# A change to a kernel

A Trainium2 kernel in raw Bass. Each change is traced through the code before it is run; then its result is given, and at the end why.

## The inputs

From the reference program:

~~~python
kernel_name = 'mk_flamingo_gated_d2_seqx_r4_040c79'
~~~

The reference program's inputs, by name, type and shape:

~~~text
x: float32 [2, 1024, 256]
ctx_768: float32 [2, 154, 192]
g_xattn: float32 [2]
g_ffn: float32 [2]
L0_xattn_Wq: float32 [256, 1024]
L0_xattn_Wk: float32 [192, 1024]
L0_xattn_Wv: float32 [192, 1024]
L0_xattn_Wo: float32 [1024, 256]
L0_xattn_bo: float32 [256]
L0_ffn_W1: float32 [8, 256, 1024]
L0_ffn_b1: float32 [8, 1024]
L0_ffn_W2: float32 [8, 512, 256]
L0_ffn_b2: float32 [8, 256]
L0_ffn_Wr: float32 [256, 8]
L0_ffn_br: float32 [8]
L1_xattn_Wq: float32 [256, 1024]
L1_xattn_Wk: float32 [192, 1024]
L1_xattn_Wv: float32 [192, 1024]
L1_xattn_Wout: float32 [1024, 256]
L1_xattn_bout: float32 [256]
L1_ffn_cn_w1: float32 [256, 256]
L1_ffn_cn_b1: float32 [256]
L1_ffn_cn_w2: float32 [256, 128]
L1_ffn_cn_b2: float32 [128]
L1_ffn_cn_w3: float32 [128, 64]
L1_ffn_cn_b3: float32 [64]
L1_ffn_cn_w4: float32 [64, 1]
L1_ffn_cn_b4: float32 [1]
L1_ffn_gc_w1: float32 [256, 128]
L1_ffn_gc_b1: float32 [128]
L1_ffn_gc_w2: float32 [128, 64]
L1_ffn_gc_b2: float32 [64]
L1_ffn_gc_w3: float32 [64, 1]
L1_ffn_gc_b3: float32 [1]
L1_ffn_adaptive_range: float32 [1]
~~~

## The kernel

This version passes the check below. Parts that the changes do not touch are left out, as marked.

~~~python
from contextlib import ExitStack
import numpy as np
import concourse.bass as bass
from concourse import mybir
F32 = mybir.dt.float32
F32R = mybir.dt.float32r
U32 = mybir.dt.uint32
ALU = mybir.AluOpType
ACT = mybir.ActivationFunctionType
AX = mybir.AxisListType
P = 128
EPS = 1e-5
# ... lines 13 to 29 left out
def flamingo(nc, t_in, out):
    B, S, D = t_in["x"].shape
    T = B * S
    NT = T // P
# ... lines 34 to 51 left out
    TOP = 2
    EARLY, MIDDLE = NT // 2, NT - 3
    SLOTS = (TOP * T + E * (P - 1)) // P
    RING = 3
    assert SLOTS % RING == 0
    with ExitStack() as ctx:
        def sb(name, shape, dt=F32):
            return ctx.enter_context(nc.sbuf_tensor(name, shape, dt))
        sems = {}
        def sem(name):
            if name not in sems:
                sems[name] = ctx.enter_context(nc.semaphore(name))
            return sems[name]
        banks = ctx.enter_context(nc.psum_tensor("banks", [P, 8, 512], F32))
# ... lines 66 to 85 left out
        before = sb("before", [P, P])
# ... lines 87 to 114 left out
            def part(self, n, pattern="p n -> p n", rows=P, dt=F32, **dims):
                view = self.buffer[0:rows, self.at:self.at + n]
                self.at += n
                if dt != F32:
                    view = view.bitcast(dt)
                return view.rearrange(pattern, **dims) if dims else view
        A_SIZE = 2 * NC * 308 + 2 * NC * 3 * P + 6 * 640 + 4 * NC * P
        L1_AT = RING * DK * H2 + E * D
# ... lines 123 to 153 left out
        probs1 = reg_a.part(2 * 640, "p (r j n) -> p r j n", r=2, j=2)
        probs_row = probs1.rearrange("p r j n -> p r (j n)")
# ... lines 156 to 189 left out
        actT_high, actT_low = split_parts(2 * H, actT_high=[P, RING, HK, P], actT_low=[P, RING, HK, P])
        Wq_high, = split_parts(NC * 2 * 2 * P + 10 * PAIR, Wq_high=[P, DK, INNER])
        Wq0_low, o0T_low = split_parts(4 * INNER, Wq0_low=[P, DK, INNER], o0T_low=[P, NC, PAIR])
        reg_b = Region("region_b", 8704)
        Wk = reg_b.part(2 * INNER, "p (k n) -> p k n", rows=CK, k=2)
        Wv = reg_b.part(2 * INNER, "p (k n) -> p k n", rows=CK, k=2)
        Wq = reg_b.part(DK * INNER, "p (k n) -> p k n", k=DK)
        Wo = reg_b.part(NC * D, "p (c n) -> p c n", c=NC)
        reg_b.at = 0
        xn_late = reg_b.part((NT - MIDDLE) * D, "p (t d) -> p t d", d=D)
        reg_b.at = 4 * INNER
        xn_early = reg_b.part(EARLY * D, "p (t d) -> p t d", d=D)
        JU = reg_b.buffer[:, 0:NT * D].rearrange("p (t d) -> p t d", d=D)
        reg_b.at = 0
        a_act = reg_b.part(H, "p (m n) -> p m n", m=HK)
        act_sum = reg_b.part(H, "p (m n) -> p m n", m=HK)
        reg_b.part(2 * RING * H)
        xg = reg_b.part(RING * D, "p (r d) -> p r d", r=RING)
        xgT = reg_b.part(RING * D, "p (r k n) -> p r k n", r=RING, k=DK)
        y_slot = reg_b.part(RING * D, "p (r d) -> p r d", r=RING)
        assert reg_b.at <= NC * 2 * 2 * P + 10 * PAIR
# ... lines 211 to 214 left out
        reg_b.at = 2 * INNER
        in_row = reg_b.part(TOP * NT * P // 2, "p (q m) -> p q m", dt=F16, q=TOP * NT)
        assert reg_b.at <= 4 * INNER
        reg_b.at = 6 * INNER
        numbered = reg_b.part(TOP * NT * SLOTS // 2, "p (q j) -> p q j", dt=F16, q=TOP * NT)
        in_tile = reg_b.part(TOP * NT * SLOTS, "p (q j) -> p q j", q=TOP * NT)
        reg_b.at = 6 * INNER + NC * D
# ... lines 222 to 228 stand in the diff
        at = [0]
        def late(n, pattern="p n -> p n", rows=P, **dims):
            view = w1_region[0:rows, at[0]:at[0] + n]
            at[0] += n
# ... lines 233 to 252 left out
        y_pair = late(4 * D, "p (r i d) -> p r i d", r=2, i=2)
# ... lines 254 to 268 left out
        top_at = sb("top_at", [P, NT, 8], U32)
        top_atf = sb("top_atf", [P, NT, TOP])
        chosen = sb("chosen", [P, TOP, NT, E])
        either = sb("either", [P, NT, E])
        totals = sb("totals", [P, NT, E])
        upto = sb("upto", [P, NT, E])
        place = sb("place", [P, NT, E])
# ... lines 276 to 282 stand in the diff
        tiles_end = sb("tiles_end", [P, E])
        tiles_base = sb("tiles_base", [P, E])
        iota_e = sb("iota_e", [P, E])
        iota_t = sb("iota_t", [P, NT])
        slot_part = sb("slot_part", [P, 2, TOP, NT])
        slot_low = sb("slot_low", [P, TOP, NT], U32)
        token_of = sb("token_of", [P, SLOTS], U32)
        token_now = sb("token_now", [P, RING], U32)
        owner_cmp = xT.ap().rearrange("p k n -> p (k n)")[0:1, 0:SLOTS * E].rearrange("p (s e) -> p s e", s=SLOTS)
# ... lines 292 to 298 stand in the diff
        sums = sb("sums", [P, 2, 4])
        recip = sb("recip", [P, 2, 4])
        scores = banks[:, 0:4, :].rearrange("p (r u) n -> p r u n", r=2)
# ... lines 302 to 324 left out
        def load_bias(eng, layer):
            bo = ("bo", "bout")[layer]
            eng.dma_start(gated_bo[:], t_in[f"L{layer}_xattn_{bo}"].partition_broadcast(P)).then_inc(sem("bo_in"), 16)
# ... lines 328 to 367 left out
        def dve_kv(dve, L, units):
            for n in units:
# ... lines 370 to 374 left out
                elif kind == "v":
                    high, low = V0[a]
                    dve.wait_ge(sem("kv_high"), n + 1)
                    last = dve.tensor_tensor(whole_values(low, half), bank.rearrange("p (c i n) -> p c i n", c=4, i=2),
                                             whole_values(high, half).bitcast(F32), ALU.subtract)
                else:
                    high, low = V0[a]
                    dve.wait_ge(sem("kv_high"), n + 1)
                    for j in range(4):
                        last = dve.tensor_tensor(rest_values(low, half, j), rest_bank(bank, j),
# ... lines 385 to 507 left out
        def pe_pairs(pe, L):
# ... lines 509 to 533 left out
            def emit(i, first, last, before=None, batch=None, after=None):
# ... lines 535 to 625 left out
            pair_bodies(pe, L, emit)
# ... lines 627 to 652 left out
        def stats_of(dve, t, which, slot=None):
            into = stats[:, t, :] if slot is None else loop_stats[:, slot, :]
            dve.bn_stats(into, tile_of(x, t)).then_inc(sem(f"stats_{which}"), 1)
        def aggregate(dve, t, which, count, signal=True, slot=None):
            if count is not None:
                dve.wait_ge(sem(f"stats_{which}"), count)
            into = mean_var[:, t] if slot is None else moments[:, slot]
            a = dve.bn_aggr(into, stats[:, t, :] if slot is None else loop_stats[:, slot, :])
            if signal:
                a.then_inc(sem(f"var_{which}"), 1)
        def pool_rstd(pool, t, n, which, count, slot=None):
            at = slice(t, t + n) if isinstance(t, int) else bass.ds(t, n)
            source = mean_var[:, at] if slot is None else moments[:, slot:slot + 1]
            pool.wait_ge(sem(f"var_{which}"), count)
            pool.tensor_tensor(mean_var[:, at], source, zero_eps[:, :].unsqueeze(1).broadcast_to([P, n, 2]), ALU.add)\
                .then_inc(sem(f"shift_{which}"), 1)
            pool.wait_ge(sem(f"shift_{which}"), count)
            pool.tensor_tensor(rstd[:, at], mean_var[:, at, 1], minus_half[:, 0:n], ALU.pow)\
                .then_inc(sem(f"rstd_{which}"), 1)
        OUT = NT - 1
        def tile_of(buf, t):
            if isinstance(t, int):
                return buf[:, t, :]
            return buf[:, bass.ds(t, 1), :].rearrange("p a d -> p (a d)")
        def column_of(buf, t):
            return buf[:, t:t + 1] if isinstance(t, int) else buf[:, bass.ds(t, 1)]
        def dve_normalize(dve, t, into):
            dve.tensor_scalar(into[:], tile_of(x, t), column_of(mean_var[:, :, 0], t), column_of(rstd, t),
# ... lines 681 to 687 stand in the diff
            dve.scalar_tensor_tensor(tile_of(x, t), y_pair[:, r, c, :], column_of(w, t), tile_of(x, t),
                                     ALU.mult, ALU.add).then_inc(sem("mixed" if c else "mixed_first"), 1)
        W2_LATE = (5, 6, 7, 8, 0, 1, 2, 3, 4, 9)
        def W2_rest(dve, piece, count):
            dve.wait_ge(sem("W2_high"), count)
            dve.tensor_tensor(tile_of(W2_low_part, piece), tile_of(W2, piece), tile_of(W2_high_part, piece).bitcast(F32),
                              ALU.subtract).then_inc(sem("W2_split"), 1)
        def add_y(dve, L, t, r, y):
            t0 = NT * L.index
            dve.wait_ge(sem("y_ps"), t0 + t + 1)
            dve.wait_ge(sem("xb_ready"), t0 + t + 1)
            dve.scalar_tensor_tensor(tile_of(x, t), y, gates[:, L.index:L.index + 1],
                                     x_biased[:, r, :], ALU.mult, ALU.add).then_inc(sem("y_done"), 1)
# ... lines 701 to 707 left out
        def dve_pairs(dve, L):
            t0, s0, x0, g0 = L.tiles, L.steps, L.pairs, L.groups
            o0 = OUT * L.index
            def mixed_pair(t):
                for n in (t, t + 1):
                    for c in range(TOP):
                        mix(dve, n, n % 2, c)
                for n in (t, t + 1):
                    dve.wait_ge(sem("mixed"), n + 1)
# ... lines 717 to 796 left out
            def emit(i, first, last, before=None, batch=None, after=None):
                for n in range(8):
                    s, t, r, g = 8 * i + n, 2 * i + n // 4, n // 4, n % 4
                    mixing = L is L1 and (not isinstance(t, int) or t + 4 < NT)
                    if g == 2 and mixing:
                        dve.wait_ge(sem("mixed"), t + 5)
# ... lines 803 to 891 left out
        def W2_high_piece(act, piece):
            act.copy(tile_of(W2_high_part, piece), tile_of(W2, piece)).then_inc(sem("W2_high"), 1)
        def act_pairs(act, L):
# ... lines 895 to 914 left out
            def exponentials(n, s):
                act.wait_ge(sem("bias_ready"), s0 + s + 1)
                if L is L0 and not (isinstance(s, int) and s < 2):
                    act.wait_ge(sem("p_norm"), s - 1)
                for u in range(L.hs):
# ... lines 920 to 922 left out
                    else:
                        into, source = probs1[:, n % 2, u, 12 * u:12 * u + KEYS], scores[:, n % 2, u, 0:KEYS]
# ... lines 925 to 927 left out
            def first_layer():
                act.wait_ge(sem("eps_ready"), 1)
                zero = zero_eps[:, 0:1]
                for high, low in V0:
                    for part in (high, low):
                        act.copy(part[:, :, 64:128], zero.unsqueeze(2).broadcast_to([P, NC, 64]))
                        z = act.copy(part[:, :, 192:320], zero.unsqueeze(2).broadcast_to([P, NC, P]))
# ... lines 935 to 945 left out
                act.wait_ge(sem("pads_zero"), 1)
# ... lines 947 to 956 left out
            def second_layer():
                act.wait_ge(sem("ey_ps"), SLOTS)
# ... lines 959 to 962 left out
                act.wait_ge(sem("pads_zero"), 2)
# ... lines 964 to 969 left out
            def emit(i, first, last, before=None, batch=None, after=None):
                for n in range(8):
                    s = 8 * i + n
                    if not (first and n == 0):
                        probsT_high((n - 1) % 8, s - 1)
                    if not (last and n == 7) and not (first and n == 0 and L is L0):
                        exponentials((n + 1) % 8, s + 1)
                    if n < 2:
                        pair_q_high(4 * i + n + 3, n + 2)
                    if n == 5 and not last:
                        x_high(i + 2)
                    if n > 5 and not last:
                        pair_q_high(4 * i + n - 1, n - 6)
                    if n % 2 == 0 and not (first and n in (0, 2)):
                        o_high((n // 2 - 2) % 4, 4 * i + n // 2 - 2)
                    if L is L0 and batch == 1 and not isinstance(i, int) and n in (1, 3, 5):
                        act.wait_ge(sem("w2_in"), 16)
                        W2_high_piece(act, 3 * i + n // 2 - 5)
                    if L is L0 and last and n > 5:
                        act_rows(act, n - 6)
            pair_bodies(act, L, emit)
# ... lines 991 to 1000 left out
            probsT_high(7, STEPS - 1)
            o_high(2, GROUPS - 2)
            act_turn(act, 0)
# ... lines 1004 to 1022 stand in the diff
                pool.wait_ge(sem("y_done"), y_done)
            pool.tensor_tensor(x_biased[:, r, :], tile_of(x, t), gated_bo[:], ALU.add).then_inc(sem("xb_ready"), 1)
        def gate_bias(pool, layer):
            pool.wait_ge(sem("bo_in"), 16 * (layer + 1))
            pool.tensor_tensor(gated_bo[:], gated_bo[:], gates[:, layer:layer + 1].broadcast_to([P, D]), ALU.mult)\
                .then_inc(sem("gbo_ready"), 1)
        def pool_first(pool):
            def emit(i, first, last, before, batch, after):
                for n in range(8):
                    s = 8 * i + n
                    pool.wait_ge(sem("recip_ready"), s + 1)
                    if not (first and n == 0):
                        pool.wait_ge(sem("pt_ps"), s)
                    pr = probs[:, n % 2, :].rearrange("p (j n) -> p j n", j=4)
                    rc = recip[:, n % 2, 0:4].unsqueeze(2)
                    pool.tensor_tensor(normed[:, 0:512].rearrange("p (j n) -> p j n", j=4), pr[:, :, 0:P],
                                       rc.broadcast_to([P, 4, P]), ALU.mult)
                    pool.tensor_tensor(normed[:, 512:640].rearrange("p (j n) -> p j n", j=4), pr[:, :, P:160],
                                       rc.broadcast_to([P, 4, 32]), ALU.mult).then_inc(sem("p_norm"), 1)
                    if first:
                        pool.wait_ge(sem("Wo_high"), 2)
                        pool.wait_ge(sem("kv_ps"), KV0)
                        pool.tensor_tensor(Wo0_low[:, n], Wo[:, n], Wo0_high[:, n].bitcast(F32), ALU.subtract)\
                            .then_inc(sem("Wo_split"), 1)
                    if first and n == 5:
                        pool_rstd(pool, 4, NT - 4, "in", 2)
                    if n in (5, 7):
                        x_and_bias(pool, 0, 2 * i + n // 2 - 2, n // 2 - 2, None if first else 2 * i + n // 2 - 3)
                    if n == 1 and not (first or is_body(i, 1)):
                        pool_rstd(pool, 2 * i - 3, 1, "out", 2 * i - 2, slot=1)
                    if n == 7 and not first:
                        pool_rstd(pool, 2 * i - 2, 1, "out", 2 * i - 1, slot=0)
            pool_rstd(pool, 0, 4, "in", 1)
# ... lines 1056 to 1059 left out
            gate_bias(pool, 0)
            pool.wait_ge(sem("gbo_ready"), 1)
            pair_bodies(pool, L0, emit)
            pool_rstd(pool, NT - 3, 1, "out", NT - 2, slot=1)
            pool_rstd(pool, NT - 2, 2, "out", OUT)
        def pool_pairs(pool):
            t0, s0 = NT, STEPS
# ... lines 1067 to 1091 stand in the diff
            pool_rstd(pool, NT - 3, 1, "out", OUT + NT - 2, slot=1)
            pool_split(pool)
            pool_rstd(pool, NT - 2, 2, "out", 2 * OUT)
        def row_of_tile(t):
# ... lines 1096 to 1102 left out
        def normalized_row(dve, t):
            dve.tensor_scalar(row_of_tile(t), x[:, t, :], mean_var[:, t, 0:1], rstd[:, t:t + 1],
                              ALU.subtract, ALU.mult).then_inc(sem("xe_ready"), 1)
# ... lines 1106 to 1127 left out
        def choose(dve, t0, t1):
            at, n = slice(t0, t1), t1 - t0
            for t in range(t0, t1, 4):
                dve.wait_ge(sem("logit_ps"), t + 4)
                last = dve.tensor_tensor(logits[:, t:t + 4],
                                         logit_bank(t)[:, t * E:(t + 4) * E].rearrange("p (t e) -> p t e", t=4),
                                         br[:, :].unsqueeze(1).broadcast_to([P, 4, E]), ALU.add)
            link(dve, last)
            for t in range(t0, t1):
                last = dve.max(top[:, t, :], logits[:, t, :])
            link(dve, last)
            for t in range(t0, t1):
                last = dve.max_index(top_at[:, t, :], top[:, t, :], logits[:, t, :])
            link(dve, last)
            link(dve, dve.tensor_copy(top_atf[:, at], top_at[:, at, 0:TOP]))
            for c in range(TOP):
                last = dve.tensor_tensor(chosen[:, c, at], iota_e[:].unsqueeze(1).broadcast_to([P, n, E]),
                                         top_atf[:, at, c].unsqueeze(2).broadcast_to([P, n, E]), ALU.is_equal)
            link(dve, last)
            dve.tensor_tensor(either[:, at], chosen[:, 0, at], chosen[:, 1, at], ALU.add)\
                .then_inc(sem("either_ready"), 1)
        route_steps = [0]
        def link(dve, ins):
            route_steps[0] += 1
            ins.then_inc(sem("route_step"), 1)
            dve.wait_ge(sem("route_step"), route_steps[0])
        def pe_routing(pe):
# ... lines 1155 to 1171 left out
            for n in range(TOP * NT):
# ... lines 1173 to 1175 left out
                mm = pe.matmul(banks[:, 6, 0:SLOTS], in_row[:, n, :], numbered[:, n, :], start=(n == 0),
                               stop=(n == TOP * NT - 1))
            mm.then_inc(sem("token_ps"), 1)
            pe_kv1(pe, range(KV1_AFTER_TOKENS, len(KV1_UNITS)))
        def pool_routing(pool):
# ... lines 1181 to 1184 left out
            for to, first, keys in ((0, 2 * P, rest), (rest, 0, KEYS)):
                shifted = pool.tensor_tensor(ctx_shifted[:, :, to:to + keys], ctxT[:, :, first:first + keys],
                                             ctx_third[:].unsqueeze(2).broadcast_to([CK, 2, keys]), ALU.add)
            shifted.then_inc(sem("ctx_shifted"), 1)
# ... lines 1189 to 1195 stand in the diff
            for t in range(NT - 4, NT):
                dve.wait_ge(sem("rstd_out"), min(t + 1, OUT))
                normalized_row(dve, t)
            choose(dve, EARLY, NT - 4)
# ... lines 1200 to 1202 left out
            link(dve, dve.tensor_copy(totals[:], banks[:, 5, 0:NT * E].rearrange("p (t e) -> p t e", t=NT)))
            for e in range(E):
                last = dve.tensor_tensor_scan(upto[:, :, e], ones[:, 0:NT], totals[:, :, e], 0.0, ALU.mult, ALU.add)
            link(dve, last)
            link(dve, dve.tensor_tensor(tiles_cmp[:], upto[:, NT - 1, :].unsqueeze(2).broadcast_to([P, E, NT]),
                                   iota_t[:].unsqueeze(1).broadcast_to([P, E, NT]), ALU.is_gt))
            link(dve, dve.tensor_reduce(tiles_of[:], tiles_cmp[:], AX.X, ALU.add))
            link(dve, dve.tensor_tensor_scan(tiles_end[:], ones[:, 0:E], tiles_of[:], 0.0, ALU.mult, ALU.add))
            link(dve, dve.tensor_tensor(tiles_base[:], tiles_end[:], tiles_of[:], ALU.subtract))
            link(dve, dve.tensor_tensor(place_i[:], upto[:], totals[:], ALU.subtract))
            link(dve, dve.tensor_tensor(place[:], place_i[:], banks[:, 4, 0:NT * E].rearrange("p (t e) -> p t e", t=NT), ALU.add))
            link(dve, dve.scalar_tensor_tensor(place_i[:], tiles_base[:].unsqueeze(1).broadcast_to([P, NT, E]), float(P),
                                          place[:], ALU.mult, ALU.add))
            for c in range(TOP):
                link(dve, dve.tensor_tensor(place[:], chosen[:, c], place_i[:], ALU.mult))
                link(dve, dve.tensor_reduce(slot_f[:, c, :], place[:], AX.X, ALU.add))
            link(dve, dve.tensor_copy(slot[:], slot_f[:]))
            link(dve, dve.tensor_scalar(slot_low[:], slot[:], P - 1, None, ALU.bitwise_and))
            dve.tensor_copy(slot_part[:, 0], slot_low[:]).then_inc(sem("row_ready"), 1)
            dve.wait_ge(sem("row_ready"), 1)
            link(dve, dve.tensor_tensor(slot_part[:, 1], slot_f[:], slot_part[:, 0], ALU.subtract))
            dve.tensor_tensor(in_tile, slot_start.unsqueeze(1).broadcast_to([P, TOP * NT, SLOTS]),
                              start_of.unsqueeze(2).broadcast_to([P, TOP * NT, SLOTS]), ALU.is_equal)\
                .then_inc(sem("in_tile_ready"), 1)
            dve.wait_ge(sem("iota16_ready"), 1)
            for n in range(TOP * NT):
                rows = dve.tensor_scalar(in_row[:, n], iota_row16, row_of[:, n:n + 1], None, ALU.is_equal)
                if n % 8 == 7:
                    rows.then_inc(sem("in_row_ready"), 1)
            link(dve, dve.tensor_tensor(owner_cmp, iota_s[0:1, :].unsqueeze(2).broadcast_to([1, SLOTS, E]),
                                   tiles_end[0:1, :].unsqueeze(1).broadcast_to([1, SLOTS, E]), ALU.is_ge))
# ... lines 1234 to 1240 stand in the diff
            link(dve, dve.tensor_scalar_mul(weight[:, 2, :], weight[:, 0, :], gates[:, 2:3]))
            dve.tensor_tensor(weight[:, 3, :], weight[:, 1, :], weight[:, 2, :], ALU.mult).then_inc(sem("weight_ready"), 1)
            for count, piece in enumerate(W2_LATE):
                W2_rest(dve, piece, 7 + count)
# ... lines 1245 to 1257 left out
        ROUNDS = SLOTS // RING
        QUERY_PARTS = 4
        QUERY_FROM = RING * (ROUNDS - 2)
# ... lines 1261 to 1263 left out
        def query_part(j):
            return j - QUERY_FROM if isinstance(j, int) and 0 <= j - QUERY_FROM < QUERY_PARTS else None
        def slot_bodies(eng, emit):
            emit(0)
            with eng.Fori(1, ROUNDS - 2) as i:
                emit(i)
            emit(ROUNDS - 2)
            emit(ROUNDS - 1)
        def is_tile(j):
            return not isinstance(j, int) or j < SLOTS
        def body_tiles(i):
            return [(RING * i + r, r) for r in range(RING)]
        def owner_of(eng, j):
            return eng.value_load(owner[0:1, j:j + 1] if isinstance(j, int) else owner[0:1, bass.ds(j, 1)],
                                  min_val=0, max_val=E - 1)
# ... lines 1279 to 1285 stand in the diff
                sp.dma_start(W1[r], w1[:, bass.ds(e, 1)].rearrange("p a k n -> p (a k) n")).then_inc(sem(f"w1_in{r}"), 16)
            sp.wait_ge(sem("owner_ready"), 1)
            load_w1(0, 0)
            sp.wait_ge(sem("kv1_ps"), len(KV1_UNITS))
# ... lines 1290 to 1294 left out
            load_w1(RING, 0)
            def emit(i):
                for j, r in body_tiles(i):
# ... lines 1298 to 1306 stand in the diff
            def turn_x(r, i):
                pe.wait_ge(sem(f"xg_in{r}"), 16 * (i + 1))
                for k in range(DK):
# ... lines 1310 to 1327 left out
            def emit(i):
                for j, r in body_tiles(i):
                    if is_tile(j + 1):
                        pe.wait_ge(sem("xgt_sb"), j + 2)
                        hidden(after(r, 1)[0], i + after(r, 1)[1])
                    if is_tile(j + 2):
                        turn_x(after(r, 2)[0], i + after(r, 2)[1])
                    e = owner_of(pe, j)
                    pe.wait_ge(sem("act_low"), j + 1)
                    if not (isinstance(j, int) and j == 0):
                        pe.wait_ge(sem("ey_sb"), j)
                    for k in range(HK):
                        w = [part[:, bass.ds(e, 1), k, :].rearrange("p a n -> p (a n)") for part in (W2_high, W2_low)]
                        mm = pe_split(pe, o_ps[:, 0:D], (actT_high[:, r, k, :], actT_low[:, r, k, :]), w, k == 0, k == HK - 1)
                    mm.then_inc(sem("ey_ps"), 1)
            slot_bodies(pe, emit)
        def act_experts(act):
# ... lines 1345 to 1348 left out
            def silu(j, r):
                e = owner_of(act, j)
                act.wait_ge(sem("ha_ps"), j + 1)
                for m in range(HK):
                    last = act.activation(a_act[:, m, :], banks[:, 2 * r, m * P:(m + 1) * P], ACT.Silu,
                                          bias=b1[:, bass.ds(e, 1), m:m + 1].rearrange("p a n -> p (a n)"))
                last.then_inc(sem("silu_done"), 1)
            def act_high(j, r, reused):
                act.wait_ge(sem("act_ready"), j + 1)
                if reused:
# ... lines 1359 to 1367 left out
            def emit(i):
                for j, r in body_tiles(i):
                    if is_tile(j + 1):
                        silu(j + 1, after(r, 1)[0])
                    if is_tile(j + 2):
                        evacuate_x(j + 2, after(r, 2)[0])
                    if is_tile(j + 1):
                        act_high(j + 1, after(r, 1)[0], not (isinstance(j, int) and j < 2))
                    if query_part(j) is not None:
                        query_high(query_part(j))
            slot_bodies(act, emit)
            act.activation(table[:, 1:2], zero_eps[:, 0:1], ACT.Exp)
        def dve_experts(dve):
# ... lines 1381 to 1383 left out
            def gated(j, r):
                e = owner_of(dve, j)
                if not (isinstance(j, int) and j == 0):
# ... lines 1387 to 1389 left out
                for m in range(HK):
                    last = dve.scalar_tensor_tensor(act_sum[:, m, :], banks[:, 2 * r + 1, m * P:(m + 1) * P],
                                                    b1[:, bass.ds(e, 1), HK + m:HK + m + 1].rearrange("p a n -> p (a n)"),
                                                    a_act[:, m, :], ALU.add, ALU.mult)
# ... lines 1394 to 1400 left out
            def emit(i):
                for j, r in body_tiles(i):
                    if is_tile(j + 1):
                        gated(j + 1, after(r, 1)[0])
                    e = owner_of(dve, j)
                    dve.wait_ge(sem("ey_ps"), j + 1)
                    if not (isinstance(j, int) and j < RING):
                        dve.wait_ge(sem(f"ey_out{r}"), 16 * i)
                    dve.tensor_tensor(y_slot[:, r], o_ps[:, 0:D], b2[:, bass.ds(e, 1), :].rearrange("p a n -> p (a n)"),
                                      ALU.add).then_inc(sem("ey_sb"), 1)
                    if is_tile(j + 1):
                        act_low(j + 1, after(r, 1)[0])
            slot_bodies(dve, emit)
        def pool_experts(pool):
            def tokens_now(j, r):
                pool.tensor_copy(token_now[:, r:r + 1], column_of(token_of, j)).then_inc(sem("token_now_ready"), 1)
            def gather_x(r, tokens=None):
                tokens = token_now[:, r:r + 1] if tokens is None else tokens
# ... lines 1419 to 1429 stand in the diff
                        pool.wait_ge(sem("token_now_ready"), j + 1)
                        pool.wait_ge(sem("xgt_ps"), j + 1)
                    if is_tile(j + 4):
                        ahead, more = after(r, 1)
                        pool.wait_ge(sem(f"xg_in{ahead}"), 16 * (i + more + 1))
                        tokens_now(j + 4, ahead)
                    if is_tile(j + 3):
                        gather_x(r)
                    if query_part(j) is not None:
                        n = query_part(j)
# ... lines 1440 to 1445 stand in the diff
            def ld(dst, src):
                eng.dma_start(dst, src).then_inc(sem("coupling_in"), 16)
            ld(cw1, t_in[n + "cn_w1"].rearrange("(k p) n -> p k n", p=P))
            ld(cw2, t_in[n + "cn_w2"].rearrange("(k p) n -> p k n", p=P))
            ld(cw3, t_in[n + "cn_w3"])
            ld(cw4, t_in[n + "cn_w4"])
            ld(gw1, t_in[n + "gc_w1"].rearrange("(k p) n -> p k n", p=P))
            ld(gw2, t_in[n + "gc_w2"])
            ld(gw3, t_in[n + "gc_w3"])
            for m in range(2):
                ld(cb1[:, m:m + 1], t_in[n + "cn_b1"][m * P:(m + 1) * P].unsqueeze(1))
            for dst, src in ((cb2, "cn_b2"), (cb3, "cn_b3"), (gb1, "gc_b1"), (gb2, "gc_b2")):
                ld(dst, t_in[n + src].unsqueeze(1))
            for dst, src in ((cb4, "cn_b4"), (gb3, "gc_b3"), (reach, "adaptive_range")):
                ld(dst, t_in[n + src].partition_broadcast(P))
# ... lines 1461 to 1477 left out
        def is_body(i, n):
            return isinstance(i, int) and i == n
# ... lines 1480 to 1634 left out
        def first_cur(dve, t):
            dve.tensor_scalar(tile_of(cur, t), tile_of(x, t), column_of(mean_var[:, :, 0], t), column_of(rstd, t),
                              ALU.subtract, ALU.mult).then_inc(sem("cur_first"), 1)
# ... lines 1638 to 1641 left out
        def turned_sum(dve, j):
            dve.wait_ge(sem("turn_ps"), j + 1)
            dve.tensor_reduce(block_sum[:, :, j], banks[:, 2 * j:2 * j + 2, :], AX.X, ALU.add).then_inc(sem("turn_sb"), 1)
        def halves(dve):
# ... lines 1646 to 1651 left out
            dve.tensor_copy(gw3_wide, gw3.broadcast_to([64, P])).then_inc(sem("gw3_wide_ready"), 1)
        def dve_coupling(dve):
# ... lines 1654 to 1663 left out
            def mean():
                dve.wait_ge(sem("turn_sb"), 2 * NB)
                sums_of = block_sum.rearrange("p k (b j) -> p k b j", b=B)
                dve.tensor_reduce(mean_sum, sums_of, AX.X, ALU.add).then_inc(sem("dve_step"), 1)
                dve.wait_ge(sem("dve_step"), next_step())
                dve.tensor_scalar_mul(mean_sb, mean_sum, 1.0 / S).then_inc(sem("mean_sb"), 1)
            def levels():
                dve.wait_ge(sem("g_sb"), 3)
                dve.tensor_scalar(level_part, g3, reach, 0.7, ALU.mult, ALU.mult).then_inc(sem("dve_step"), 1)
# ... lines 1673 to 1681 left out
            def coefficients(j, c):
# ... lines 1683 to 1688 left out
                dve.tensor_scalar(c_up[:, c, tiles], tf[:, tiles], slope[:, 0:1], level[:, 0, b:b + 1],
                                  ALU.mult, ALU.add).then_inc(sem("dve_step"), 1)
                dve.wait_ge(sem("dve_step"), next_step())
            def mixed(j, c):
# ... lines 1693 to 1709 left out
            def two_cycles():
                dve.tensor_tensor(both[:, 0, :], c_down[:, 0, :], c_up[:, 1, :], ALU.mult)
                dve.tensor_tensor(both[:, 1, :], c_up[:, 0, :], c_up[:, 1, :], ALU.add).then_inc(sem("dve_step"), 1)
# ... lines 1713 to 1718 left out
                dve.tensor_tensor(gains[:, :, 0], turned_gains[:, :, 1], std, ALU.add).then_inc(sem("dve_step"), 1)
                next_step()
            def last_factors(j):
# ... lines 1722 to 1727 left out
                dve.tensor_tensor(last_gains[:, tiles, :], gains[:, tiles, :], last_part[:, tiles, :], ALU.add)\
                    .then_inc(sem("gains_ready"), 1)
            def finish(j):
                dve.wait_ge(sem("gains_ready"), j + 1)
                for n in range(4 * j + 2, 4 * j + 4):
                    m = dve.tensor_scalar(x[:, n, :], cur[:, n, :], last_gains[:, n, 0:1], mean_var[:, n, 0:1],
                                          ALU.mult, ALU.add)
# ... lines 1735 to 1737 left out
                for n in range(4 * j, 4 * j + 4):
# ... lines 1739 to 1742 left out
                    m = dve.scalar_tensor_tensor(x[:, n, :], turned_x[:, n, :], last_gains[:, n, 1:2], x[:, n, :],
                                                 ALU.mult, ALU.add)
                    if n % 2 == 1:
                        m.then_inc(sem("x_final"), 1)
            for kind, *at_ in MIXES:
# ... lines 1748 to 1759 left out
                elif kind == "mix":
                    mixed(*at_)
# ... lines 1762 to 1769 left out
        def pool_split(pool):
# ... lines 1771 to 1776 left out
            for part in (cw_high, cw_low):
                for k in range(DK):
                    t = pool.tensor_tensor(part[:, k, D:2 * D], part[:, 1 - k, 0:D].bitcast(F32),
                                           signs[:, 4 + k:5 + k].broadcast_to([P, D]), ALU.mult)
            t.then_inc(sem("cw_split"), 1)
        def pool_coupling(pool):
            pool.wait_ge(sem("o2_ps"), 2 * GROUPS)
            for j in range(NB):
                tiles = slice(4 * j, 4 * j + 4)
                pool.wait_ge(sem("cur_first"), 4 * j + 4)
                for h in range(2):
                    src = slice(128, 256) if h == 0 else slice(0, 128)
                    half = pool.tensor_tensor(
                        turned_x[:, tiles, h * 128:(h + 1) * 128].rearrange("p t (s n) -> p t s n", s=2),
                        cur[:, tiles, src].rearrange("p t (s n) -> p t s n", s=2),
                        signs[:, 2 * h:2 * h + 2].unsqueeze(1).broadcast_to([P, 4, 2]).unsqueeze(3)
                        .broadcast_to([P, 4, 2, 64]), ALU.mult)
                half.then_inc(sem("x_turned"), 1)
        @block.sync
        def _(sp):
# ... lines 1797 to 1807 left out
            load_bias(sp, 0)
# ... lines 1809 to 1824 left out
            sp.dma_start(stored_rows[:, MIDDLE:NT], xn_late).then_inc(sem("xn_stored"), 16)
            sp.wait_ge(sem("xn_stored"), 48)
            sp.wait_ge(sem("logit_ps"), NT)
# ... lines 1828 to 1838 stand in the diff
                sp.dma_start(outs[:, 2 * n:2 * n + 2], x[:, 2 * n:2 * n + 2]).then_inc(sem("stored"), 16)
            sp.wait_ge(sem("stored"), 16 * PAIRS)
        @block.gpsimd
        def _(pool):
            pool.memset(ident[:], 0.0).then_inc(sem("ident_zero"), 1)
            pool.memset(ones[:], 1.0).then_inc(sem("ones_ready"), 1)
            pool.iota(iota_e[:], [[1, E]], base=0, channel_multiplier=0, allow_small_or_imprecise_dtypes=True)
            pool.iota(iota_t[:], [[P, NT]], base=0, channel_multiplier=0, allow_small_or_imprecise_dtypes=True)
# ... lines 1847 to 1853 stand in the diff
                               pattern=[[1, P]], channel_multiplier=-1).then_inc(sem("before_ready"), 1)
            pool.memset(zero_eps[:, 0:1], 0.0)
            pool.memset(zero_eps[:, 1:2], EPS)
# ... lines 1857 to 1860 left out
            pool.affine_select(out=ident[:], in_=ident[:], compare_op=ALU.not_equal, fill=1.0, base=0,
                               pattern=[[-1, P]], channel_multiplier=1).then_inc(sem("ident_ready"), 1)
            pool.memset(signs[:, 0:4:3], 1.0)
            pool.memset(signs[:, 1:3], -1.0)
            for k, base, up in ((0, 64, 1), (1, -63, -1)):
                pool.affine_select(out=signs[:, 4 + k:5 + k], in_=ones[:, 0:1], compare_op=ALU.is_ge, fill=-1.0, base=-base,
                                   pattern=[[0, 1]], channel_multiplier=up)
            pool.memset(probs, 0.0).then_inc(sem("pads_zero"), 1)
            pool_first(pool)
# ... lines 1870 to 1885 stand in the diff
        def _(act):
            act_pairs(act, L0)
            act_routing(act)
# ... lines 1889 to 1892 left out
        def _(dve):
# ... lines 1894 to 1905 left out
            dve.tensor_reduce(ctx_sum[:], ctxT[:, :, :], AX.X, ALU.add).then_inc(sem("ctx_sum"), 1)
# ... lines 1907 to 1936 left out
def kernel(**inputs):
# ... lines 1938 to 1941 left out
    for name in _INS:
        a = np.ascontiguousarray(inputs[name])
        arrays[f"in_{name}"] = a
        aps[name] = nc.dram_tensor(f"in_{name}", a.shape, mybir.dt.from_np(a.dtype), kind="ExternalInput").ap()
    shape = arrays["in_x"].shape
    out = nc.dram_tensor("out", shape, F32, kind="ExternalOutput").ap()
# ... lines 1948 to 1950 left out
~~~

## The check

Each version is built for the chip and then run in the instruction-level simulator with its race detector on. The run must end, and the outputs must be finite and agree with the reference within bounds. A version can fail by a data race, a semaphore race, a deadlock, NaN or inf, wrong values, a read of memory that it has not written, or a refusal by the build. The simulator fills memory that was never written with NaN and refuses most reads of bytes that still belong to an earlier tile. The race detector takes semaphore waits and drains, with what follows from them, as order. Queue order serves between TensorE's matmuls and transposes, except in the row-tile case below; on another engine it does not order a compute instruction's write after an earlier compute instruction's read, whatever the distance. It also counts as data races, when nothing orders them, two engines on one PSUM bank and 32-partition quadrant, reads included; two matmuls from different row tiles of one tiling mode into one bank and quadrant; and two Pool instructions in which different Q7 cores both read or both write the same 16 partitions, the cores being counted from each operand's start partition. A wait on an engine's compute instruction covers its earlier compute instructions. Most reads of SBUF or PSUM bytes last written under another tensor's name are refused, padding included.

## Change 1, to the kernel above

~~~diff
--- before.py
+++ after.py
@@ -222,7 +222,7 @@
         iota_s = reg_b.part(SLOTS)
         slot_start = reg_b.part(SLOTS)
         iota_row = reg_b.part(P)
-        token_id = reg_b.part(NT)
+        signed_id = reg_b.part(TOP * NT)
         iota_row16 = reg_b.part(P // 2, dt=F16)
         b1_rows = reg_b.part(P, rows=E * 2 * HK)
         assert reg_b.at <= 8704
@@ -276,7 +276,9 @@
         place_i = sb("place_i", [P, NT, E])
         slot_f = sb("slot_f", [P, TOP, NT])
         slot = sb("slot", [P, TOP, NT], U32)
-        slot_now = sb("slot_now", [P, 2, TOP], U32)
+        home = sb("home", [P, SLOTS], U32)
+        home_now = sb("home_now", [P, RING], U32)
+        row_number = sb("row_number", [P, 1])
         weight = sb("weight", [P, 4, NT])
         tiles_cmp = sb("tiles_cmp", [P, E, NT])
         tiles_of = sb("tiles_of", [P, E])
@@ -292,7 +294,7 @@
         owner_f = sb("owner_f", [1, SLOTS])
         owner = sb("owner", [1, SLOTS], mybir.dt.int32)
         xn_rows = nc.dram_tensor("xn_rows", [T, D], F32, kind="Internal").ap()
-        y_slots = nc.dram_tensor("y_slots", [SLOTS * P, D], F32, kind="Internal").ap()
+        y_rows = nc.dram_tensor("y_rows", [TOP * T + P, D], F32, kind="Internal").ap()
         row_of = slot_part[:, 0].rearrange("p c t -> p (c t)")
         start_of = slot_part[:, 1].rearrange("p c t -> p (c t)")
         negmax = sb("negmax", [P, 2, 4])
@@ -681,7 +683,7 @@
                               ALU.subtract, ALU.mult).then_inc(sem("xn_ready"), 1)
         def mix(dve, t, r, c):
             if c == 0:
-                dve.wait_ge(sem(f"gathered{r}"), 32 * (t // 2 + 1) if isinstance(t, int) else (t - r) * 16 + 32)
+                dve.wait_ge(sem(f"gathered{r}"), 16 * (t // 2 + 1) if isinstance(t, int) else (t - r) * 8 + 16)
             else:
                 dve.wait_ge(sem("mixed_first"), t + 1)
             w = weight[:, 2 + c, :]
@@ -1004,19 +1006,6 @@
             o_high(3, GROUPS - 1)
             act_turn(act, 1)
             act_turn(act, 2)
-        def slots_now(pool, t, r, reused):
-            if isinstance(t, int):
-                now = slot[:, :, t]
-            else:
-                now = slot[:, :, bass.ds(t, 1)].rearrange("p c a -> p (c a)")
-            if reused is not None:
-                pool.wait_ge(sem("mixed"), reused if not isinstance(reused, int) else t - 1)
-            pool.tensor_copy(slot_now[:, r, :], now).then_inc(sem("slot_now_ready"), 1)
-        def gather(pool, t, r):
-            for c in range(TOP):
-                pool.indirect_dma_start(out=y_pair[:, r, c, :], out_offset=None, in_=y_slots,
-                                        in_offset=bass.IndirectOffsetOnAxis(ap=slot_now[:, r, c:c + 1], axis=0))\
-                    .then_inc(sem(f"gathered{r}"), 16)
         def x_and_bias(pool, t0, t, r, y_done):
             pool.wait_ge(sem("xn_ready"), t0 + t + 1)
             if y_done is not None:
@@ -1067,25 +1056,17 @@
             def emit(i, first, last):
                 for n in range(8):
                     s, t, r, g = 8 * i + n, 2 * i + n // 4, n // 4, n % 4
-                    gathering = not isinstance(t, int) or t + 5 < NT
                     pool.wait_ge(sem("recip_ready"), s0 + s + 1)
-                    if g == 1 and gathering:
-                        pool.wait_ge(sem("slot_now_ready"), t + 6)
                     rc = recip[:, n % 2, 0:2].unsqueeze(2).broadcast_to([P, 2, 320])
                     pool.tensor_tensor(probs1[:, n % 2], probs1[:, n % 2], rc, ALU.mult).then_inc(sem("p_norm"), 1)
                     if g == 0 and (not isinstance(t, int) or 1 <= t <= NT - 4):
                         pool_rstd(pool, t + 3, 1, "in", t + 4, slot=3 - r)
-                    if g == 0 and gathering:
-                        slots_now(pool, t + 5, 1 - r, t + 4)
-                    if g == 1 and gathering:
-                        gather(pool, t + 5, 1 - r)
                     if n in (5, 7):
                         x_and_bias(pool, t0, 2 * i + n // 2 - 2, n // 2 - 2, None if first else t0 + 2 * i + n // 2 - 3)
                     if n == 1 and not (first or is_body(i, 1)):
                         pool_rstd(pool, 2 * i - 3, 1, "out", OUT + 2 * i - 2, slot=1)
                     if n == 7 and not first:
                         pool_rstd(pool, 2 * i - 2, 1, "out", OUT + 2 * i - 1, slot=0)
-            gate_bias(pool, 1)
             pool_rstd(pool, 2, 2, "in", 4)
             pool.wait_ge(sem("gbo_ready"), 2)
             pair_bodies(pool, L1, emit)
@@ -1189,7 +1170,7 @@
             pool.wait_ge(sem("in_tile_ready"), 1)
             for c in range(TOP):
                 n = slice(c * NT, (c + 1) * NT)
-                pool.tensor_tensor(numbered[:, n], in_tile[:, n], token_id.unsqueeze(2).broadcast_to([P, NT, SLOTS]),
+                pool.tensor_tensor(numbered[:, n], in_tile[:, n], signed_id[:, n].unsqueeze(2).broadcast_to([P, NT, SLOTS]),
                                    ALU.mult).then_inc(sem("numbered_ready"), 1)
         def dve_routing(dve):
             dve.tensor_copy(iota_row16, iota_row).then_inc(sem("iota16_ready"), 1)
@@ -1234,7 +1215,17 @@
             link(dve, dve.tensor_reduce(owner_f[:], owner_cmp, AX.X, ALU.add))
             dve.tensor_scalar(owner[:], owner_f[:], float(E - 1), None, ALU.min).then_inc(sem("owner_ready"), 1)
             dve.wait_ge(sem("token_ps"), 1)
-            dve.tensor_copy(token_of[:], banks[:, 6, 0:SLOTS]).then_inc(sem("token_ready"), 1)
+            marks = banks[:, 6, 0:SLOTS]
+            home_parts = in_row.rearrange("p q m -> p (q m)").bitcast(F32)
+            token_f, second, empty = [home_parts[:, n * SLOTS:(n + 1) * SLOTS] for n in range(3)]
+            dve.tensor_scalar(token_f, marks, -1.0, None, ALU.mult)
+            dve.tensor_scalar(second, marks, 0.0, float(T), ALU.is_lt, ALU.mult)
+            link(dve, dve.tensor_scalar(empty, marks, 0.0, row_number[:], ALU.is_equal, ALU.mult))
+            link(dve, dve.tensor_tensor(token_f, token_f, marks, ALU.max))
+            link(dve, dve.tensor_scalar(token_f, token_f, 1.0, -1.0, ALU.max, ALU.add))
+            dve.tensor_copy(token_of[:], token_f).then_inc(sem("token_ready"), 1)
+            link(dve, dve.tensor_tensor(second, second, empty, ALU.add))
+            dve.tensor_tensor(home[:], second, token_f, ALU.add).then_inc(sem("home_ready"), 1)
             dve.wait_ge(sem("margin_exp"), 1)
             link(dve, dve.tensor_scalar_add(weight[:, 2, :], weight[:, 1, :], 1.0))
             link(dve, dve.reciprocal(weight[:, 0, :], weight[:, 2, :]))
@@ -1279,7 +1270,6 @@
         def after(r, n):
             return (r + n) % RING, (r + n) // RING
         def sp_experts(sp):
-            ys = y_slots.rearrange("(j p) d -> p j d", p=P)
             w1 = t_in["L0_ffn_W1"].rearrange("e (k p) n -> p e k n", p=P)
             def load_w1(j, r):
                 e = owner_of(sp, j)
@@ -1298,9 +1288,15 @@
                     if is_tile(j + 4):
                         sp.wait_ge(sem("hg_ps"), j + 2)
                         load_w1(j + 4, after(r, 1)[0])
-                    sp.wait_ge(sem("ey_sb"), j + 1)
-                    sp.dma_start(tile_of(ys, j), y_slot[:, r]).then_inc(sem(f"ey_out{r}"), 16)
-            slot_bodies(sp, emit)
+            emit(0)
+            with sp.Fori(1, ROUNDS - 2) as i:
+                emit(i)
+            emit(ROUNDS - 2)
+        def load_y(sp, t):
+            homes = y_rows[0:TOP * T].rearrange("(c t p) d -> p c t d", c=TOP, p=P)
+            if t >= 2:
+                sp.wait_ge(sem("mixed"), t - 1)
+            sp.dma_start(y_pair[:, t % 2], homes[:, :, t]).then_inc(sem(f"gathered{t % 2}"), 16)
         def pe_experts(pe):
             pe.wait_ge(sem("owner_ready"), 1)
             pe.wait_ge(sem("token_ready"), 1)
@@ -1419,11 +1415,18 @@
                 pool.indirect_dma_start(out=xg[:, r, :], out_offset=None, in_=xn_rows,
                                         in_offset=bass.IndirectOffsetOnAxis(ap=tokens, axis=0))\
                     .then_inc(sem(f"xg_in{r}"), 16)
+            def home_next(j, r):
+                pool.tensor_copy(home_now[:, r:r + 1], column_of(home, j)).then_inc(sem("home_now_ready"), 1)
+            def scatter_y(r):
+                pool.indirect_dma_start(out=y_rows, out_offset=bass.IndirectOffsetOnAxis(ap=home_now[:, r:r + 1], axis=0),
+                                        in_=y_slot[:, r], in_offset=None).then_inc(sem(f"ey_out{r}"), 16)
             pool.wait_ge(sem("xn_stored"), 48)
             pool.wait_ge(sem("token_ready"), 1)
             for j in range(RING):
                 gather_x(j, token_of[:, j:j + 1])
             tokens_now(RING, 0)
+            pool.wait_ge(sem("home_ready"), 1)
+            home_next(0, 0)
             def emit(i):
                 for j, r in body_tiles(i):
                     if is_tile(j + 3):
@@ -1440,6 +1443,14 @@
                         pool.wait_ge(sem("query_high"), n + 1)
                         pool.tensor_tensor(Wq_low_parts[:, n], Wq1_parts[:, n], Wq_high_parts[:, n].bitcast(F32),
                                            ALU.subtract).then_inc(sem("query_low"), 1)
+                    pool.wait_ge(sem("home_now_ready"), j + 1)
+                    pool.wait_ge(sem("ey_sb"), j + 1)
+                    if is_tile(j + 1):
+                        ahead, more = after(r, 1)
+                        if not (isinstance(i, int) and i + more == 0):
+                            pool.wait_ge(sem(f"ey_out{ahead}"), 16 * (i + more))
+                        home_next(j + 1, ahead)
+                    scatter_y(r)
             slot_bodies(pool, emit)
         def load_coupling(eng):
             n = "L1_ffn_"
@@ -1828,11 +1839,14 @@
             load_queries(sp, 1)
             load_outputs(sp, 1)
             sp_experts(sp)
+            sp.wait_ge(sem("xb_ready"), NT)
+            load_bias(sp, 1)
             for r in range(RING):
                 sp.wait_ge(sem(f"ey_out{r}"), 16 * (SLOTS // RING))
-            load_bias(sp, 1)
-            sp.wait_ge(sem("mixed"), 4)
-            load_coupling(sp)
+            for t in range(NT):
+                if t == 6:
+                    load_coupling(sp)
+                load_y(sp, t)
             outs = out.rearrange("b s d -> (b s) d").rearrange("(t p) d -> p t d", p=P)
             for n in range(PAIRS):
                 sp.wait_ge(sem("x_final"), n + 1)
@@ -1847,7 +1861,10 @@
             pool.iota(iota_s, [[1, SLOTS]], base=0, channel_multiplier=0, allow_small_or_imprecise_dtypes=True)
             pool.iota(slot_start, [[P, SLOTS]], base=0, channel_multiplier=0, allow_small_or_imprecise_dtypes=True)
             pool.iota(iota_row, [[1, P]], base=0, channel_multiplier=0, allow_small_or_imprecise_dtypes=True)
-            pool.iota(token_id, [[P, NT]], base=0, channel_multiplier=1, allow_small_or_imprecise_dtypes=True)\
+            pool.iota(signed_id[:, 0:NT], [[P, NT]], base=1, channel_multiplier=1, allow_small_or_imprecise_dtypes=True)
+            pool.iota(signed_id[:, NT:2 * NT], [[-P, NT]], base=-1, channel_multiplier=-1,
+                      allow_small_or_imprecise_dtypes=True)
+            pool.iota(row_number[:], [[0, 1]], base=TOP * T, channel_multiplier=1, allow_small_or_imprecise_dtypes=True)\
                 .then_inc(sem("iota_ready"), 1)
             pool.wait_ge(sem("ones_ready"), 1)
             pool.affine_select(out=before[:], in_=ones[:], compare_op=ALU.is_gt, fill=0.0, base=0,
@@ -1870,16 +1887,9 @@
             pool_routing(pool)
             pool_experts(pool)
             pool.wait_ge(sem("ey_sb"), SLOTS)
-            for r in range(RING):
-                pool.wait_ge(sem(f"ey_out{r}"), 16 * (SLOTS // RING))
-            for t in range(5):
-                if t == 2:
-                    pool_rstd(pool, 0, 2, "in", 3)
-                slots_now(pool, t, t % 2, None if t < 2 else t - 1)
-                pool.wait_ge(sem("slot_now_ready"), t + 1)
-                gather(pool, t, t % 2)
-                if t == 1:
-                    pool.memset(probs1, 0.0).then_inc(sem("pads_zero"), 1)
+            pool.memset(probs1, 0.0).then_inc(sem("pads_zero"), 1)
+            gate_bias(pool, 1)
+            pool_rstd(pool, 0, 2, "in", 3)
             pool_pairs(pool)
             pool_coupling(pool)
         @block.scalar
~~~

### Trace

1. Hunks in order.
   - `token_id` (NT) becomes `signed_id` (TOP*NT) in region_b.
   - `slot_now` goes; `home`, `home_now` and `row_number` come.
   - DRAM `y_slots` becomes `y_rows`, `[TOP*T + P, D]`.
   - `mix` waits for multiples of 16 on `gathered{r}`.
   - `slots_now` and `gather` go, with their calls in `pool_pairs`; `gate_bias(pool, 1)` moves earlier.
   - `numbered` multiplies by `signed_id`.
   - DVE routing derives `token_of` and `home` from bank 6, using `in_row` bytes as scratch.
   - SP stops storing `y_slot`, drops the last round and gains `load_y`.
   - Pool gains `home_next` and `scatter_y`.
   - The SP tail is reordered; iotas are added; the Pool tail loses its `ey_out` waits.

2. Sizes. `Wo0_low[:, n]` for n<8 suggests NC=8. INNER=1024, D=256, H=512, NT=16, T=2048, E=8 and SLOTS=39 fit every printed assert. INNER, H and E are inferred, since their defining lines are left out. `signed_id` adds 16 floats: 8192+39+39+128+32+64+128 = 8622, under 8704. The new `sb` tensors add under 200 bytes per partition.

3. Is a signed number exact in F16? Magnitudes now reach T=2048, which F16 holds exactly. First choices carry +(token+1) and second choices -(token+1). One row at most lands in each slot, so `marks` is exact.

4. Decoding.
   - mark 5: `token_f` = max(-5,5)=5, then 4; `second`=0, `empty`=0, home 4.
   - mark -5: `token_f`=4, `second`=2048, home 2052.
   - mark 0: `token_f` = max(0,1)-1 = 0, `empty`=4096+p, home 4096+p, inside 4224 rows.
   
   All 4096 real rows are written once, so `load_y` reads no unwritten row.

5. Ordering inside that block. The first `link` waits on `empty`, whose completion covers the two before it. Each in-place `token_f` step is linked. `home` reads linked `second` and `token_f`. Each instruction has only `marks` from PSUM, and the pointer scalar is `[P,1]`. `row_number` is written by the iota that carries `iota_ready`; the DVE wait on it is in left-out lines.

6. Does anyone overwrite the scratch after `token_ready`, while `home` is still being formed? Scratch covers floats 2048 to 2165 of region_b. `xg` starts at 8H=4096, so the gathers miss it. `a_act` is 0 to 512. `actT_high` starts at 1024 and its slot 2 does overlap. ACT writes it only after `act_ready`, a DVE increment that comes after `home` in DVE order. `in_row` itself was last read by the matmuls under `token_ps`. This closes at `act.wait_ge(sem("act_ready"), j + 1)`. `marks` has no reader after `token_ready`.

7. `home_now`. `home_next(0,0)` makes `home_now_ready` 1; tile j waits j+1 and `home_next(j+1)` makes it j+2.
   - j=0: ahead=1, more=0, i=0, no wait, and slot 1 is fresh.
   - j=2: ahead=0, more=1, `ey_out0` ≥ 16, meaning scatter 0 is complete.
   - i=5, r=1: ahead=2, `ey_out2` ≥ 80, which is tile 14, the previous user.
   - j=38: no next tile.
   
   The offset slot is never rewritten under a DMA, and one `ey_out` semaphore never has two in flight. DVE's wait on `16 * i` before writing `y_slot` remains valid.

8. Can Pool's new wait on `ey_sb` j+1 stall the pipe? `gather_x(r)` for j+3 is issued before it. PE at j needs x of j+2 and `ey_sb` j, among others. ACT's `query_high` for j does not depend on Pool's later code in the lines printed. No cycle appears. With the stores gone, SP's dropped last round had only `is_tile(j + 4)` loads, false from j=35.

9. Layer-1 loads. `load_y(0)` and `load_y(1)` follow all three `ey_out` waits of 208. `load_y(t)` waits `mixed` ≥ t-1, so tile t-2 has been mixed and its `gathered` wait passed. Loop wait: t=6, r=0 gives 64 = 16*4; t=7, r=1 gives 64. Both agree with four loads. The shapes are `[P,2,D]` on both sides. `load_coupling` at t=6 follows the `mixed` ≥ 4 wait of t=5, the same bound as before.

10. Bias. SP overwrites `gated_bo` after `xb_ready` ≥ NT, so all layer-0 reads are over. Pool's `gate_bias` waits for `bo_in` 32. SP can reach that without the Pool tail, so no deadlock arises.

11. Removed Pool waits on `ey_out`. `pads_zero` 2 now implies `ey_sb` 39, but not that all scatters are complete. `probs1` is in region_a and `y_slot` in region_b, so the memset misses the DMA's source. Later region_b writes of layer 1 derive from mixed x, hence from `gathered`, hence from SP's `ey_out` waits. Lines 964 to 969 are left out; no printed line breaks this.

12. Do two scatters write the same bytes of `y_rows`? Real rows are distinct. Empty slots go to 4096+p whatever the tile. Rounding each expert to tiles leaves trailing tiles unused unless nearly all experts waste a whole tile: 4096 pairs fill at least 32 tiles, and 39 are walked. So several adjacent tiles at the end are probably wholly empty and all write rows 4096 to 4223.

13. Does anything order scatter 37 against scatter 38? At j=37 Pool waits `ey_sb` 38, then for `home_next(38, 2)` waits `ey_out2` ≥ 192, which is tile 35. It issues scatter 37 on `ey_out1`. At j=38 it waits `home_now_ready` 39 and `ey_sb` 39 and issues scatter 38 on `ey_out2`. Nothing on Pool waits on `ey_out1` for 37. DVE's `y_slot` waits cover only the tile three back. The Trainium skill's DMA page says two DMAs on the same engine or queue are not ordered; only the completion semaphore orders them. These are two unordered DRAM writes to rows 4096+p. Nobody reads those rows, so the values survive, but the access pair is a race. If the footprint is taken as all of `y_rows`, scatters 0 and 1 already clash.

14. Weighing. Arithmetic, semaphore counts, aliases and loads close. The one unordered pair is the overlapping scatters into the spare rows of `y_rows`. Its doubt is whether the detector records a DRAM scatter's rows. The forecast is a data race, with a pass as the serious alternative.

Verdict before the run: it fails with a data race (chance of passing: 46 in 100).

### Result

The version failed with a data race.

~~~text
RaceCondition: Single-core race (core 0)
WRITE(y_rows) without proper synchronization with prior op WRITE(y_rows) that updates ey_out1 to 48, but this WRITE only waited on ey_out1 >= 32. Both are SDMA packets (numbered per (queue, engine) ring, over the whole run, in the order their producers registered them): prior is packet #18 on SWDGE queue 0 (qPoolDynamic) engine 8; current is packet #20 on SWDGE queue 0 (qPoolDynamic) engine 8: same ring (engine 8), but no packet from #18 up to (not including) #20 carries DMB or WB, and a bit on the later packet itself orders nothing before it. Remedy: DMB or WB on the earlier packet (or one be [cut]
Prior Instruction I-952 :  PL DMACopy out=[dt.float32@y_rows_set:[[256, 4224], [1, 256]]] in=[dt.float32@region_b_set+5888:[[8704, 128], [1, 256]], dt.uint32@home_now_set+1:[[3, 128], [1, 1]], R[Pool_last_index_950]] queue=qPoolDynamic mode=Copy oob_is_err=True cce_op=AluOpType.bypass single_packet=False ant_dge_precooked=False  update:S[ey_out1]+=16
Current Instruction I-982 :  PL DMACopy out=[dt.float32@y_rows_set:[[256, 4224], [1, 256]]] in=[dt.float32@region_b_set+6144:[[8704, 128], [1, 256]], dt.uint32@home_now_set+2:[[3, 128], [1, 1]], R[Pool_last_index_980]] queue=qPoolDynamic mode=Copy oob_is_err=True cce_op=AluOpType.bypass single_packet=False ant_dge_precooked=False  update:S[ey_out2]+=16
~~~

## Trying a fix

Steps 12 and 13 found this: the two `WRITE(y_rows)` are the scatters of tiles 7 (`ey_out1` to 48) and 8 (`home_now` column 2), whose wait on `ey_out1` reached only 32. A repair must complete each scatter before the next; Pool's wait needs no memory.

~~~diff
--- before.py
+++ after.py
@@ -1451,4 +1451,7 @@
                             pool.wait_ge(sem(f"ey_out{ahead}"), 16 * (i + more))
                         home_next(j + 1, ahead)
+                    if not (isinstance(j, int) and j == 0):
+                        behind, done = after(r, 2)
+                        pool.wait_ge(sem(f"ey_out{behind}"), 16 * (i + done))
                     scatter_y(r)
             slot_bodies(pool, emit)
~~~

Before tile 8 the new wait asks `ey_out1` for 48, tile 7's full count; for r = 0 it asks `ey_out2` for 16 * i. Each wait names a scatter already issued, so it cannot close a cycle, and the next increment of that semaphore comes later on Pool. By the chain every pair of scatters is ordered. No memory is added. What remains is a fault hidden behind the first, in the layer-1 loads or the reordered tail; a pass is more likely. Chance of passing: 83 in 100.

The patched version passed the check.

The pass confirms that completing each scatter before the next closes the fault; the patched version was not run on a chip. The tries' "A repair must complete each scatter before the next" is too strong: spare rows of their own for each tile, through `row_number` and `y_rows`, would also separate the writes. The patch cures the fault but gives up all overlap between scatters, also where two tiles share no empty partition. It leaves the `ahead` wait redundant.

## Why change 1 failed

The Trainium skill's DMA page gives the rule: one engine or queue does not order two DMAs' writes, and the completion semaphore does. Before the change, SP stored each tile to its own rows of `y_slots`, so two stores in flight never met and needed no order.

On a chip the order is just as absent, but `load_y` reads only `y_rows[0:TOP * T]`, so the disputed rows are never read. The code indicates no harm to the output; this was not run on a chip.

The trace in hindsight. Steps 12 and 13 decided it, and they hold: spare rows shared by all tiles, and Pool waits that never reach the scatter just before. Before scatter j, the wait ahead of `home_next` reaches tile j-2.

Step 13 illustrated with tiles 37 and 38, but the run stopped much earlier. Step 12 looked at wholly empty trailing tiles, whereas two tiles that are empty in one common partition suffice. Step 13's conditional about scatters 0 and 1 rests on a whole-tensor footprint. The reported pair is a later one, so the detector likely follows actual rows. The report settles the doubt in step 14: the detector does record the writes of a DRAM scatter.

Step 2's sizes were partly inferred, and the row count and region width in the message agree with them. Steps 5, 6, 8 and 11 leaned partly on left-out lines.

To carry over. When stores to rows of their own become indirect scatters with a shared dump row, check whether two scatters that can be in flight together can name the same row, and if so whether a completion wait stands between them. A wait for the scatter that last used the buffer slot does not cover the ones issued since.
